# A change to a kernel

A Trainium2 kernel in raw Bass. Each change is traced through the code before it is run; then its result is given, and at the end why.

## The inputs

From the reference program:

~~~python
kernel_name = 'mk_recurrent_d1_jaxref_r8_78c6a6'
~~~

The reference program's inputs, by name, type and shape:

~~~text
L0_attn_h: float32 [4, 512, 128]
L0_attn_Wq: float32 [128, 1024]
L0_attn_Wk: float32 [128, 1024]
L0_attn_Wv: float32 [128, 1024]
L0_attn_Wo: float32 [1024, 128]
L0_attn_gamma: float32 [128]
L0_attn_beta: float32 [128]
L0_ffn_router_w: float32 [8, 128]
L0_ffn_gate_w: float32 [8, 352, 128]
L0_ffn_up_w: float32 [8, 352, 128]
L0_ffn_down_w: float32 [8, 128, 352]
~~~

## The kernel

This version passes the check below. Parts that the changes do not touch are left out, as marked.

~~~python
from contextlib import ExitStack
import concourse.bass as bass
from concourse import mybir
F32 = mybir.dt.float32
F32R = mybir.dt.float32r
I32, U32 = mybir.dt.int32, mybir.dt.uint32
ALU = mybir.AluOpType
ACT = mybir.ActivationFunctionType
AX_X = mybir.AxisListType.X
P = 128
D = 128
BATCH, SEQ = 4, 512
TOKENS = BATCH * SEQ
TILES = TOKENS // P
BT = SEQ // P
GROUPS = TILES // BT
HEADS, DH = 16, 64
PAIRS = HEADS // 2
UNITS = BATCH * PAIRS
SCALE = 1.0 / DH ** 0.5
LN_EPS = 1e-5
EXPERTS, INTER = 8, 352
STEPS = 4
CHOICES = 2
PICKS = CHOICES * TOKENS
SLOTS = (PICKS + (P - 1) * EXPERTS) // P + 1
ROW = D + 2
CHUNKS = [128, 128, 96]
NC = len(CHUNKS)
A, B = 0, 1
def program(nc, x_in, wqkv_in, wo_in, gamma_in, beta_in, router_in, gate_up_in, down_in, out):
    ctx = ExitStack()
    with ctx:
        def sb(name, shape, dt=F32):
            return ctx.enter_context(nc.sbuf_tensor(name, shape, dt))
        def sem(name):
            return ctx.enter_context(nc.semaphore(name))
# ... lines 38 to 43 left out
        xnT = tokens_t[:, 0:TOKENS]
        x_unit = tokens_t[:, TOKENS:].rearrange("p (s t) -> p s t", s=2)
        ident = sb("ident", [P, P])
        gamma = sb("gamma", [P, D])
        beta = sb("beta", [P, D])
# ... lines 49 to 55 left out
        router = sb("router", [D, EXPERTS])
# ... lines 57 to 62 left out
        before = sb("before", [P, P])
# ... lines 64 to 79 left out
        down = sb("down", [P, EXPERTS, NC, D])
        down_flat = down[:].rearrange("p e c d -> p (e c d)")
        rows = sb("rows", [P, 4, D])
        rows_meta = sb("rows_meta", [P, SLOTS, 2])
# ... lines 84 to 87 left out
        wqkv = sb("wqkv", [D, PAIRS, 3, P])
        wqk_split = sb("wqk_split", [D, PAIRS, 2, 2, P], F32R)
        wo = sb("wo", [P, PAIRS, D])
        wo_flat = wo[:].rearrange("p a d -> p (a d)")
        w_unit = sb("w_unit", [D, 2, 2, 2, P], F32R)
        q_hi = sb("q_hi", [P, SEQ], F32R)
        q_lo = sb("q_lo", [P, SEQ], F32R)
        k_hi = sb("k_hi", [P, SEQ], F32R)
        k_lo = sb("k_lo", [P, SEQ], F32R)
        q_stack = sb("q_stack", [P, 2, 2, SEQ], F32R)
        k_hi_stack = sb("k_hi_stack", [P, 2, 2, SEQ], F32R)
        k_lo_stack = sb("k_lo_stack", [P, 2, 2, SEQ], F32R)
# ... lines 100 to 109 left out
        up_w = tokens_t[:, 0:EXPERTS * INTER]
        late = sb("late", [P, 2 * 2 * BT * SEQ])
        probsT = late[:].rearrange("p (s h j i) -> p s h j i", s=2, h=2, j=BT)
        blank = late[:, 0:SLOTS * ROW].rearrange("p (i c) -> p i c", c=ROW)
        picked = late[:, 0:TILES * CHOICES * D].rearrange("p (t k d) -> p t k d", k=CHOICES, d=D)
        attnT = sb("attnT", [P, SEQ])
        bank = [ctx.enter_context(nc.psum_tensor(f"bank{i}", [P, SEQ], F32)) for i in range(3)]
        score = ctx.enter_context(nc.psum_tensor("score", [P, BT, SEQ], F32))
        extra = ctx.enter_context(nc.psum_tensor("extra", [P, SEQ], F32))
        misc = [bank[0], bank[1]]
        tr_bank = [bank[2], extra]
        logits_bank, order_bank = bank[2], extra
# ... lines 122 to 125 left out
        sorted_rows = nc.dram_tensor("sorted_rows", [SLOTS * P, ROW], F32).ap()
        results = nc.dram_tensor("results", [PICKS + SLOTS * P, D], F32).ap()
        x_loaded = [sem(f"x_loaded{g}") for g in range(GROUPS)]
        router_loaded, const_loaded, wqkv_loaded, wo_loaded = sem("router_loaded"), sem("const_loaded"), sem("wqkv_loaded"), sem("wo_loaded")
        gate_up_loaded, down_loaded, meta_loaded = sem("gate_up_loaded"), sem("down_loaded"), sem("meta_loaded")
        rows_loaded = [sem(f"rows_loaded{s}") for s in range(4)]
        returned = [sem(f"returned{s}") for s in range(4)]
# ... lines 133 to 135 left out
        xnT_ready, xnT_hi_ready, xnT_f32_ready, xnT_lo_ready = sem("xnT_ready"), sem("xnT_hi_ready"), sem("xnT_f32_ready"), sem("xnT_lo_ready")
        logits_ready, shifted_ready, router_exp_ready, route_step = sem("logits_ready"), sem("shifted_ready"), sem("router_exp_ready"), sem("route_step")
        wqk_hi_ready, wqk_lo_ready = sem("wqk_hi_ready"), sem("wqk_lo_ready")
# ... lines 139 to 141 left out
        blank_step, blank_ready, blank_moved, scattered, staged_ready = sem("blank_step"), sem("blank_ready"), sem("blank_moved"), sem("scattered"), sem("staged_ready")
# ... lines 143 to 145 left out
        product_ready, result_ready, index_ready = sem("product_ready"), sem("result_ready"), sem("index_ready")
        z_copied, summed_ready, gate_silu_ready = sem("z_copied"), sem("summed_ready"), sem("gate_silu_ready")
        unit_loaded = [sem("unit_loaded0"), sem("unit_loaded1")]
        stack_loaded = [sem("stack_loaded0"), sem("stack_loaded1")]
        q_ready, k_ready, v_ready = sem("q_ready"), sem("k_ready"), sem("v_ready")
        q_hi_ready, q_lo_ready, k_hi_ready, k_lo_ready, v_copied = (
            sem("q_hi_ready"), sem("q_lo_ready"), sem("k_hi_ready"), sem("k_lo_ready"), sem("v_copied"))
# ... lines 153 to 160 left out
        def group(t, g):
            return t[:, bass.ds(g * BT, BT), :] if not isinstance(g, int) else t[:, g * BT:(g + 1) * BT, :]
        def cols(t, g, n):
            return t[:, bass.ds(g * n, n)] if not isinstance(g, int) else t[:, g * n:(g + 1) * n]
        def columns(t, at, n):
            return t[:, bass.ds(at, n)] if not isinstance(at, int) else t[:, at:at + n]
        def spread(t, n):
            return t.unsqueeze(2).to_broadcast([t.shape[0], t.shape[1], n])
# ... lines 169 to 177 left out
        def over_tiles(eng, body):
            for s in range(4):
                body(s, s, 0)
            with eng.Fori(1, SLOTS // 4 - 1) as j:
                for s in range(4):
                    body(4 * j + s, s, j)
            for s in range(4):
                body(SLOTS - 4 + s, s, SLOTS // 4 - 1)
        def is_first(u):
            return isinstance(u, int) and u == 0
        def from_unit(u, n):
            return not isinstance(u, int) or u >= n
        def is_last(u, n):
            return isinstance(u, int) and u == n - 1
        @block.sync
        def _(sp):
            for g in range(GROUPS):
                sp.dma_start(group(x, g), group(x_in, g)).then_inc(x_loaded[g], 16)
            sp.dma_start(router[:], router_in).then_inc(router_loaded, 16)
            sp.dma_start(wqkv[:], wqkv_in).then_inc(wqkv_loaded, 16)
            sp.wait_ge(blank_ready, 1)
            sp.dma_start(sorted_rows.rearrange("(i p) c -> p i c", p=P), blank).then_inc(blank_moved, 16)
            sp.dma_start(wo[:], wo_in).then_inc(wo_loaded, 16)
            for c in range(NC):
                sp.dma_start(down[0:CHUNKS[c], :, c, :], down_in.rearrange("(e i) d -> i e d", e=EXPERTS)
                             [c * P:c * P + CHUNKS[c], :, :]).then_inc(down_loaded, 16)
            sp.dma_start(gamma[:], gamma_in.partition_broadcast(P)).then_inc(const_loaded, 16)
            sp.dma_start(beta[:], beta_in.partition_broadcast(P)).then_inc(const_loaded, 16)
            def load_unit(u, slot):
                b, pair = u // PAIRS, u % PAIRS
                if isinstance(u, int):
                    w_src, x_src = wqk_split[:, pair], xnT[:, b * SEQ:(b + 1) * SEQ]
                else:
                    w_src = wqk_split[:, bass.ds(pair, 1)].rearrange("p o a s c -> p (o a) s c")
                    x_src = xnT[:, bass.ds(b * SEQ, SEQ)]
                if not isinstance(u, int) or u >= 2:
                    sp.wait_ge(v_ready, u - 1)
                sp.dma_start(w_unit[:, slot].bitcast(F32), w_src.bitcast(F32)).then_inc(unit_loaded[slot], 16)
                sp.dma_start(x_unit[:, slot, :], x_src).then_inc(unit_loaded[slot], 16)
            def stack_unit(u, slot):
                for ready, src, stacks in ((q_hi_ready, q_hi, [q_stack[0:DH, slot]]),
                                           (q_lo_ready, q_lo, [q_stack[DH:P, slot]]),
                                           (k_hi_ready, k_hi, [k_hi_stack[0:DH, slot], k_hi_stack[DH:P, slot]]),
                                           (k_lo_ready, k_lo, [k_lo_stack[0:DH, slot], k_lo_stack[DH:P, slot]])):
                    sp.wait_ge(ready, u + 1)
                    for dst in stacks:
                        for h in (A, B):
                            sp.dma_start(dst[:, h, :].bitcast(F32), src[h * DH:(h + 1) * DH, :].bitcast(F32)).then_inc(stack_loaded[slot], 16)
            sp.wait_ge(wqk_lo_ready, 1)
            sp.wait_ge(xnT_f32_ready, GROUPS)
            load_unit(0, 0)
            load_unit(1, 1)
            stack_unit(0, 0)
            stack_unit(1, 1)
            with sp.Fori(0, UNITS // 2 - 1) as i:
                load_unit(2 * i + 2, 0)
                stack_unit(2 * i + 2, 0)
                load_unit(2 * i + 3, 1)
                stack_unit(2 * i + 3, 1)
            sp.wait_ge(v_ready, UNITS)
            for part, w in ((0, gate_w), (1, up_w)):
                sp.dma_start(w.rearrange("p (e n) -> p e n", e=EXPERTS), gate_up_in.rearrange("e p n -> p e n")[:, :, part * INTER:(part + 1) * INTER])\
                    .then_inc(gate_up_loaded, 16)
            sp.wait_ge(scattered, 16 * (PICKS // P))
            def load_rows(i, s, j):
                if from_unit(i, 4):
                    sp.wait_ge(rows_t_ready, i - 3)
                src = sorted_rows[i * P:(i + 1) * P, 0:D] if isinstance(i, int) else sorted_rows[bass.ds(i * P, P), 0:D]
                sp.dma_start(rows[:, s, :], src).then_inc(rows_loaded[s], 16)
                if is_last(i, 4):
                    sp.dma_start(rows_meta[:], sorted_rows.rearrange("(i p) c -> p i c", p=P)[:, :, D:ROW])\
                        .then_inc(meta_loaded, 16)
            over_tiles(sp, load_rows)
            for s in range(4):
                sp.wait_ge(returned[s], 16 * (SLOTS // 4))
            by_token = results[0:PICKS, :].rearrange("(t p k) d -> p t k d", p=P, k=CHOICES)
            for g in range(GROUPS):
                sp.dma_start(picked[:, g * BT:(g + 1) * BT], by_token[:, g * BT:(g + 1) * BT]).then_inc(picked_loaded[g], 16)
            for g in range(GROUPS):
                sp.wait_ge(fin_ready, g + 1)
                sp.dma_start(group(out, g), group(z, g)).then_inc(stored, 16)
            sp.wait_ge(stored, 16 * GROUPS)
        @block.gpsimd
        def _(pool):
# ... lines 262 to 271 left out
            for e in range(EXPERTS):
                nc.gpsimd.memset(rank[:, :, e], float(EXPERTS - e)).then_inc(consts_ready, 1)
            nc.gpsimd.memset(ones[:], 1.0).then_inc(order_consts, 1)
            pool.wait_ge(order_consts, 1)
            nc.gpsimd.affine_select(out=before[:], in_=ones[:], compare_op=ALU.is_gt, fill=0.0,
                                    base=0, pattern=[[1, P]], channel_multiplier=-1).then_inc(order_consts, 1)
            nc.gpsimd.iota(order_int[:, 0:TILES], pattern=[[P, TILES]], base=0, channel_multiplier=0).then_inc(order_consts, 1)
            nc.gpsimd.iota(order_int[:, TILES:], pattern=[[1, SLOTS]], base=0, channel_multiplier=0).then_inc(order_consts, 1)
            nc.gpsimd.iota(meta[:, :, :, 0].bitcast(U32), pattern=[[CHOICES * P, TILES], [1, CHOICES]], base=0,
                           channel_multiplier=CHOICES).then_inc(order_consts, 1)
            pool.wait_ge(order_consts, 4)
            nc.gpsimd.tensor_copy(order[:], order_int[:]).then_inc(order_float, 1)
            nc.gpsimd.memset(blank, 0.0).then_inc(blank_step, 1)
            pool.wait_ge(blank_step, 1)
            nc.gpsimd.iota(blank[:, :, D].bitcast(U32), pattern=[[P, SLOTS]], base=PICKS, channel_multiplier=1)\
                .then_inc(blank_ready, 1)
            def normalise(n, kind, half):
                pool.wait_ge(inv_ready, n + 1)
                pool.sem_inc(pool_turn, 1)
                for it in (2 * half, 2 * half + 1):
                    nc.gpsimd.tensor_scalar(probs[:, kind, it, :], probs[:, kind, it, :],
                                            inv_sum[:, kind, it:it + 1], 1.0, ALU.mult, ALU.mult)\
                        .then_inc(probs_ready, 1)
            def scatter_tokens(t, k):
                u = CHOICES * t + k
                nc.gpsimd.tensor_copy(staged[:, 0:D], xn[:, bass.ds(t, 1), :].rearrange("p o d -> p (o d)"))\
                    .then_inc(staged_ready, 1)
                nc.gpsimd.tensor_copy(staged[:, D:ROW], meta[:, bass.ds(t, 1), k, :].rearrange("p o c -> p (o c)"))\
                    .then_inc(staged_ready, 1)
                nc.gpsimd.tensor_copy(staged_position[:], position_int[:, bass.ds(u, 1)]).then_inc(staged_ready, 1)
                pool.wait_ge(staged_ready, 3 * (u + 1))
                pool.sem_inc(pool_turn, 1)
                nc.gpsimd.indirect_dma_start(out=sorted_rows, out_offset=bass.IndirectOffsetOnAxis(ap=staged_position[:], axis=0),
                                             in_=staged[:], in_offset=None, bounds_check=SLOTS * P - 1)\
                    .then_inc(scattered, 16)
            with pool.Fori(0, TILES) as t:
                for k in range(CHOICES):
                    n = STEPS * (CHOICES * t + k)
                    normalise(n, A, 0)
                    normalise(n + 1, A, 1)
                    pool.wait_ge(positions_ready, 1)
                    pool.wait_ge(blank_moved, 16)
                    scatter_tokens(t, k)
                    normalise(n + 2, B, 0)
                    normalise(n + 3, B, 1)
                    pool.wait_ge(scattered, 16 * (CHOICES * t + k + 1))
                    pool.sem_inc(pool_turn, 1)
            def return_rows(i, s, j):
                if s == 0 and not isinstance(i, int):
                    pool.wait_ge(fin_var_ready, j)
                    pool.sem_inc(pool_turn, 1)
                    nc.gpsimd.tensor_tensor(rstd[:, 0:2], var_eps[:, 0:2], minus_half[:, 0:2], ALU.pow)\
# ... lines 324 to 329 left out
                if is_first(i):
                    pool.wait_ge(meta_loaded, 16)
                nc.gpsimd.tensor_copy(rows_index[:, s:s + 1], index.bitcast(U32)).then_inc(index_ready, 1)
                pool.wait_ge(index_ready, i + 1)
                pool.wait_ge(result_ready, i + 1)
                pool.sem_inc(pool_turn, 1)
                nc.gpsimd.indirect_dma_start(out=results, out_offset=bass.IndirectOffsetOnAxis(ap=rows_index[:, s:s + 1], axis=0),
                                             in_=result[:, s, :], in_offset=None, bounds_check=PICKS + SLOTS * P - 1)\
                    .then_inc(returned[s], 16)
            over_tiles(pool, return_rows)
        @block.scalar
        def _(act):
            for g in range(GROUPS):
                act.wait_ge(xnT_ready, g + 1)
                nc.scalar.activation(cols(xnT_hi, g, SEQ), score[:, g, :], ACT.Copy).then_inc(xnT_hi_ready, 1)
                nc.scalar.activation(cols(xnT, g, SEQ), score[:, g, :], ACT.Copy).then_inc(xnT_f32_ready, 1)
            act.wait_ge(wqkv_loaded, 16)
            nc.scalar.activation(wqk_split[:, :, :, 0, :], wqkv[:, :, 0:2, :], ACT.Copy).then_inc(wqk_hi_ready, 1)
            def copy_hi(u, ready, b, hi, hi_ready):
                act.wait_ge(ready, u + 1)
                nc.scalar.activation(hi[:], misc[b][:], ACT.Copy).then_inc(hi_ready, 1)
            def exps(n, kind, half):
                act.wait_ge(bias_ready, n + 1)
                if from_unit(n, STEPS):
                    act.wait_ge(probsT_ready, 2 * (n - STEPS + 1))
                for it in (2 * half, 2 * half + 1):
                    nc.scalar.activation(probs[:, kind, it, :], score[:, it, :], ACT.Exp,
                                         bias=exp_bias[:, kind, it:it + 1], scale=SCALE,
                                         accum_out=exp_sum[:, kind, it:it + 1]).then_inc(exp_ready, 1)
            def copy_probsT(n, u, slot, kind, half):
                if kind == A and half == 0 and from_unit(u, 2):
                    act.wait_ge(attn_ready, u - 1)
                it = 2 * half
                act.wait_ge(probsT_ready, 2 * n + 1)
                nc.scalar.activation(probsT[:, slot, kind, :, it * P:(it + 1) * P],
                                     tr_bank[0][:].rearrange("p (j i) -> p j i", i=P), ACT.Copy)\
                    .then_inc(copied_by_act, 1)
            def copy_attn(u, slot):
                act.wait_ge(attn_ready, u + 1)
                nc.scalar.activation(attnT[:], misc[PV_BANK[slot]][:], ACT.Copy).then_inc(attn_copied, 1)
            copy_hi(0, q_ready, Q_BANK[0], q_hi, q_hi_ready)
            copy_hi(0, k_ready, K_BANK[0], k_hi, k_hi_ready)
            act.wait_ge(shifted_ready, 1)
            nc.scalar.activation(prob[:], left[:], ACT.Exp).then_inc(router_exp_ready, 1)
            def unit(u, slot, turn):
                nxt, n = 1 - slot, STEPS * u
                if from_unit(u, 2):
                    copy_attn(u - 2, slot)
                if not is_last(u, UNITS):
                    act.wait_ge(stack_loaded[slot], 16 * STACK_DMAS * (turn + 1))
                    copy_hi(u + 1, q_ready, Q_BANK[nxt], q_hi, q_hi_ready)
                exps(n, A, 0)
                if from_unit(u, 1):
                    copy_probsT(n - 2, u - 1, nxt, B, 0)
                if not is_last(u, UNITS):
                    copy_hi(u + 1, k_ready, K_BANK[nxt], k_hi, k_hi_ready)
                if from_unit(u, 1):
                    copy_probsT(n - 1, u - 1, nxt, B, 1)
                exps(n + 1, A, 1)
                if is_first(u):
                    act.wait_ge(blank_moved, 16)
                    nc.scalar.activation(z[:], xn[:], ACT.Copy).then_inc(z_copied, 1)
                copy_probsT(n, u, slot, A, 0)
                exps(n + 2, B, 0)
                copy_probsT(n + 1, u, slot, A, 1)
                exps(n + 3, B, 1)
# ... lines 396 to 419 left out
        def _(dve):
            def scale_group(g):
                dve.wait_ge(rstd_ready, g + 1)
                for t in range(BT):
                    tile = g * BT + t
                    last = nc.vector.tensor_scalar(xn[:, tile, :], x[:, tile, :], first_mean_var[:, g, t, 0:1],
                                                   first_rstd[:, tile:tile + 1], ALU.subtract, ALU.mult)
                last.then_inc(xn_ready, 1)
            for g in range(GROUPS):
                dve.wait_ge(x_loaded[g], 16)
                for t in range(BT):
                    last = nc.vector.bn_stats(stats[:, t, :], x[:, g * BT + t, :])
                last.then_inc(stat_step, 1)
                dve.wait_ge(stat_step, 2 * g + 1)
                for t in range(BT):
                    last = nc.vector.bn_aggr(first_mean_var[:, g, t, :], stats[:, t, :])
                last.then_inc(stat_step, 1)
                dve.wait_ge(stat_step, 2 * g + 2)
                if g >= 1:
                    dve.wait_ge(rstd_ready, g)
                nc.vector.tensor_scalar(var_eps[:], first_mean_var[:, g, :, 1], 1.0, LN_EPS, ALU.mult, ALU.add)\
                    .then_inc(var_ready, 1)
                if g >= 1:
                    scale_group(g - 1)
            scale_group(GROUPS - 1)
            for g in range(GROUPS):
                dve.wait_ge(xnT_f32_ready, g + 1)
                nc.vector.tensor_tensor(cols(xnT_lo, g, SEQ), score[:, g, :], cols(xnT_hi, g, SEQ).bitcast(F32),
                                        ALU.subtract).then_inc(xnT_lo_ready, 1)
            dve.wait_ge(wqk_hi_ready, 1)
            nc.vector.tensor_tensor(wqk_split[:, :, :, 1, :], wqkv[:, :, 0:2, :],
                                    wqk_split[:, :, :, 0, :].bitcast(F32), ALU.subtract).then_inc(wqk_lo_ready, 1)
            step = [0]
            def link(instruction):
                step[0] += 1
                instruction.then_inc(route_step, 1)
                dve.wait_ge(route_step, step[0])
            lg = logits_bank[:, 0:TILES * EXPERTS].rearrange("p (t e) -> p t e", e=EXPERTS)
            dve.wait_ge(logits_ready, 1)
            link(nc.vector.reduce_max(best[:], lg, AX_X))
            nc.vector.tensor_tensor(left[:], lg, spread(best[:], EXPERTS), ALU.subtract).then_inc(shifted_ready, 1)
            def pick(values, out):
                link(nc.vector.reduce_max(best[:], values, AX_X))
                link(nc.vector.tensor_tensor(eq[:], values, spread(best[:], EXPERTS), ALU.is_equal))
                link(nc.vector.tensor_tensor(eq[:], eq[:], rank[:], ALU.mult))
                link(nc.vector.reduce_max(best[:], eq[:], AX_X))
                link(nc.vector.tensor_tensor(out, eq[:], spread(best[:], EXPERTS), ALU.is_equal))
# ... lines 467 to 512 left out
                link(nc.vector.reduce_sum(expert_of[:], above[:], AX_X))
                nc.vector.tensor_scalar(expert_int[:], expert_of[:], float(EXPERTS - 1), None, ALU.min)\
                    .then_inc(experts_ready, 1)
            def copy_lo(u, ready_hi, hi, lo, lo_ready, b):
                dve.wait_ge(ready_hi, u + 1)
                nc.vector.tensor_tensor(lo[:], misc[b][:], hi[:].bitcast(F32), ALU.subtract).then_inc(lo_ready, 1)
            def maxima(n, kind, half):
                its = slice(2 * half, 2 * half + 2)
                dve.wait_ge(scores_ready, 2 * (n + 1))
                nc.vector.reduce_max(row_max[:, kind, its], score[:, its, :], AX_X).then_inc(max_ready, 1)
                dve.wait_ge(max_ready, n + 1)
                nc.vector.tensor_scalar(exp_bias[:, kind, its], row_max[:, kind, its], -SCALE, None, ALU.mult)\
                    .then_inc(bias_ready, 1)
            def inverse(n, kind, half):
                its = slice(2 * half, 2 * half + 2)
                dve.wait_ge(exp_ready, 2 * (n + 1))
                nc.vector.reciprocal(inv_sum[:, kind, its], exp_sum[:, kind, its]).then_inc(inv_ready, 1)
            def copy_v(u, slot):
                dve.wait_ge(v_ready, u + 1)
                nc.vector.tensor_copy(v_unit[:, slot].rearrange("p t c -> p (t c)"), misc[V_BANK[slot]][:])\
                    .then_inc(v_copied, 1)
            def copy_probsT(n, u, slot, kind, half):
                if kind == A and half == 0 and from_unit(u, 2):
                    dve.wait_ge(attn_ready, u - 1)
                it = 2 * half + 1
                dve.wait_ge(probsT_ready, 2 * n + 2)
                nc.vector.tensor_copy(probsT[:, slot, kind, :, it * P:(it + 1) * P],
                                      tr_bank[1][:].rearrange("p (j i) -> p j i", i=P)).then_inc(copied_by_dve, 1)
            def add_proj(u, slot):
                dve.wait_ge(proj_ready, u + 1)
                to = group(z, u // PAIRS)
                nc.vector.tensor_tensor(to, misc[PROJ_BANK[slot]][:].rearrange("p (t d) -> p t d", d=D), to, ALU.add)\
                    .then_inc(proj_added, 1)
            copy_lo(0, q_hi_ready, q_hi, q_lo, q_lo_ready, Q_BANK[0])
            copy_lo(0, k_hi_ready, k_hi, k_lo, k_lo_ready, K_BANK[0])
            route()
            def unit(u, slot, turn):
                nxt, n = 1 - slot, STEPS * u
                if from_unit(u, 1):
                    inverse(n - 1, B, 1)
                maxima(n, A, 0)
                if not is_last(u, UNITS):
                    copy_lo(u + 1, q_hi_ready, q_hi, q_lo, q_lo_ready, Q_BANK[nxt])
                if from_unit(u, 1):
                    copy_probsT(n - 2, u - 1, nxt, B, 0)
                inverse(n, A, 0)
                maxima(n + 1, A, 1)
                if not is_last(u, UNITS):
                    copy_lo(u + 1, k_hi_ready, k_hi, k_lo, k_lo_ready, K_BANK[nxt])
                if is_first(u):
                    sort()
                copy_v(u, slot)
                if from_unit(u, 1):
                    copy_probsT(n - 1, u - 1, nxt, B, 1)
                inverse(n + 1, A, 1)
                maxima(n + 2, B, 0)
                if from_unit(u, 2):
                    add_proj(u - 2, slot)
                if is_first(u):
                    dve.wait_ge(z_copied, 1)
                copy_probsT(n, u, slot, A, 0)
                inverse(n + 2, B, 0)
                maxima(n + 3, B, 1)
                copy_probsT(n + 1, u, slot, A, 1)
# ... lines 577 to 663 left out
        def _(pe):
            def split_matmul(dst, w_hi, w_lo, m_hi, m_lo):
                nc.tensor.matmul(dst, w_hi, m_hi, start=True, stop=False)
                nc.tensor.matmul(dst, w_hi, m_lo, start=False, stop=False)
                return nc.tensor.matmul(dst, w_lo, m_hi, start=False, stop=True)
            pe.wait_ge(ident_ready, 1)
            for g in range(GROUPS):
                pe.wait_ge(xn_ready, g + 1)
                for t in range(BT):
                    last = nc.tensor.transpose(score[:, g, t * P:(t + 1) * P], xn[:, g * BT + t, :], ident[:])
                last.then_inc(xnT_ready, 1)
            pe.wait_ge(router_loaded, 16)
            pe.wait_ge(xnT_f32_ready, GROUPS)
            for t in range(TILES):
                last = nc.tensor.matmul(logits_bank[:, t * EXPERTS:(t + 1) * EXPERTS], xnT[:, t * P:(t + 1) * P],
                                        router[:], start=True, stop=True)
            last.then_inc(logits_ready, 1)
            def early(value):
                if not isinstance(value, int):
                    pe.compute_val(value)
                return value
            def project(u, slot, turn, part, b, ready, at):
                if part == 0:
                    pe.wait_ge(unit_loaded[slot], 32 * (turn + 1))
                w = w_unit[:, slot, part]
                split_matmul(misc[b][:], w[:, 0, :], w[:, 1, :], columns(xnT_hi, at, SEQ), columns(xnT_lo, at, SEQ))\
                    .then_inc(ready, 1)
            def project_v(u, slot, b, at):
                w = columns(wqkv_flat, at, P)
                for jt in range(BT):
                    last = nc.tensor.matmul(misc[b][:, jt * P:(jt + 1) * P], x_unit[:, slot, jt * P:(jt + 1) * P], w,
                                            start=True, stop=True)
                last.then_inc(v_ready, 1)
            def scores(n, kind, half, slot, turn):
                if kind == A and half == 0:
                    pe.wait_ge(stack_loaded[slot], 16 * STACK_DMAS * (turn + 1))
                if from_unit(n, 2):
                    pe.wait_ge(exp_ready, 2 * (n - 1))
                for it in (2 * half, 2 * half + 1):
                    q = q_stack[:, slot, kind, it * P:(it + 1) * P]
                    nc.tensor.matmul(score[:, it, :], q, k_hi_stack[:, slot, kind, :], start=True, stop=False)
                    nc.tensor.matmul(score[:, it, :], q, k_lo_stack[:, slot, kind, :], start=False, stop=True)\
                        .then_inc(scores_ready, 1)
            def transposes(n, kind, half):
                if is_first(n):
                    pe.wait_ge(order_read, 1)
                for j, copied in ((0, copied_by_act), (1, copied_by_dve)):
                    it = 2 * half + j
                    pe.wait_ge(probs_ready, 2 * n + j + 1)
                    if from_unit(n, 1):
                        pe.wait_ge(copied, n)
                    for jt in range(BT):
                        last = nc.tensor.transpose(tr_bank[j][:, jt * P:(jt + 1) * P],
                                                   probs[:, kind, it, jt * P:(jt + 1) * P], ident[:])
                    last.then_inc(probsT_ready, 1)
            def attend(u, slot, key_tiles):
# ... lines 720 to 728 left out
                if key_tiles[-1] == BT - 1:
                    last.then_inc(attn_ready, 1)
            def out_project(u, b, at):
                pe.wait_ge(attn_copied, u + 1)
                w = columns(wo_flat, at, D)
                for it in range(BT):
                    last = nc.tensor.matmul(misc[b][:, it * D:(it + 1) * D], attnT[:, it * P:(it + 1) * P], w,
                                            start=True, stop=True)
                last.then_inc(proj_ready, 1)
            pe.wait_ge(wo_loaded, 16)
            pe.wait_ge(xnT_lo_ready, GROUPS)
            project(0, 0, 0, 0, Q_BANK[0], q_ready, 0)
            project(0, 0, 0, 1, K_BANK[0], k_ready, 0)
            def count():
                pe.wait_ge(order_consts, 2)
                pe.wait_ge(running_ready, 1)
                ranks, counts = order_bank[:, 0:TILES * EXPERTS], order_bank[:, TILES * EXPERTS:(TILES + 1) * EXPERTS]
                nc.tensor.matmul(ranks, before[:], both[:].rearrange("p t e -> p (t e)"), start=True, stop=False)
                nc.tensor.matmul(ranks, ones[:], left[:].rearrange("p t e -> p (t e)"), start=False, stop=True)
                nc.tensor.matmul(counts, ones[:], running[:, 1, TILES - 1, :], start=True, stop=True)\
                    .then_inc(order_counted, 1)
            def unit(u, slot, turn):
                more = not is_last(u, UNITS)
                nxt, n = 1 - slot, STEPS * u
                next_tokens = early((u + 1) // PAIRS * SEQ)
                v_weights = early(u % PAIRS * (3 * P) + 2 * P)
                out_weights = early((u - 2) % PAIRS * D) if from_unit(u, 2) else None
                scores(n, A, 0, slot, turn)
                if more:
                    if is_first(u):
                        pe.wait_ge(k_lo_ready, 1)
                    project(u + 1, nxt, turn + slot, 0, Q_BANK[nxt], q_ready, next_tokens)
                    if from_unit(u, 2):
                        pe.wait_ge(attn_copied, u - 1)
                    else:
                        pe.wait_ge(*((v_copied, 1) if u else (q_lo_ready, 1)))
                    project(u + 1, nxt, turn + slot, 1, K_BANK[nxt], k_ready, next_tokens)
                if is_first(u):
                    count()
                if from_unit(u, 1):
                    transposes(n - 2, B, 0)
                scores(n + 1, A, 1, slot, turn)
                if more:
                    pe.wait_ge(q_lo_ready, u + 2)
                else:
                    pe.wait_ge(proj_added, u - 2)
                project_v(u, slot, V_BANK[slot], v_weights)
                if from_unit(u, 1):
                    transposes(n - 1, B, 1)
                scores(n + 2, B, 0, slot, turn)
                if from_unit(u, 2):
                    if more:
                        pe.wait_ge(k_lo_ready, u + 2)
                    out_project(u - 2, PROJ_BANK[slot], out_weights)
                transposes(n, A, 0)
                if from_unit(u, 1):
                    pe.wait_ge(v_copied, u + 1)
                    attend(u - 1, nxt, (0, 1))
                scores(n + 3, B, 1, slot, turn)
                transposes(n + 1, A, 1)
                if from_unit(u, 1):
                    attend(u - 1, nxt, (2, 3))
            over_units(pe, unit)
            transposes(STEPS * UNITS - 2, B, 0)
            transposes(STEPS * UNITS - 1, B, 1)
            out_project(UNITS - 2, PROJ_BANK[0], (UNITS - 2) % PAIRS * D)
# ... lines 795 to 846 left out
            pe.wait_ge(gate_up_loaded, 32)
            pe.wait_ge(down_loaded, 16 * NC)
            over_tiles(pe, tile)
            down_product(SLOTS - 2, 0, early(expert(SLOTS - 2) * (NC * D)))
            transpose_hidden(SLOTS - 1, 1)
            down_product(SLOTS - 1, 1, early(expert(SLOTS - 1) * (NC * D)))
Q_BANK = [1, 0]
K_BANK = [0, 1]
V_BANK = [0, 1]
PROJ_BANK = [1, 0]
PV_BANK = [1, 0]
STACK_DMAS = 12
LN_STEPS = 4
def kernel(L0_attn_h, L0_attn_Wq, L0_attn_Wk, L0_attn_Wv, L0_attn_Wo, L0_attn_gamma, L0_attn_beta,
           L0_ffn_router_w, L0_ffn_gate_w, L0_ffn_up_w, L0_ffn_down_w):
# ... lines 862 to 864 left out
    def tiles(a):
        return np.asarray(a).reshape(TILES, P, D).transpose(1, 0, 2)
    def pairs(w):
        return np.asarray(w).reshape(D, PAIRS, P)
    arrays = {
# ... lines 870 to 880 left out
    args = [nc.dram_tensor(name, a.shape, mybir.dt.from_np(a.dtype), kind="ExternalInput").ap()
            for name, a in arrays.items()]
    out = nc.dram_tensor("out", (P, TILES, D), F32, kind="ExternalOutput").ap()
# ... lines 884 to 888 left out
~~~

## The check

Each version is built for the chip and then run in the instruction-level simulator with its race detector on. The run must end, and the outputs must be finite and agree with the reference within bounds. A version can fail by a data race, a semaphore race, a deadlock, NaN or inf, wrong values, a read of memory that it has not written, or a refusal by the build. The simulator fills memory that was never written with NaN and refuses most reads of bytes that still belong to an earlier tile.

## Change 1, to the kernel above

~~~diff
--- before.py
+++ after.py
@@ -20,6 +20,7 @@
 SCALE = 1.0 / DH ** 0.5
 LN_EPS = 1e-5
 EXPERTS, INTER = 8, 352
+SPLITS = [slice(0, 2), slice(2, PAIRS)]
 STEPS = 4
 CHOICES = 2
 PICKS = CHOICES * TOKENS
@@ -110,7 +111,6 @@
         up_w = tokens_t[:, 0:EXPERTS * INTER]
         late = sb("late", [P, 2 * 2 * BT * SEQ])
         probsT = late[:].rearrange("p (s h j i) -> p s h j i", s=2, h=2, j=BT)
-        blank = late[:, 0:SLOTS * ROW].rearrange("p (i c) -> p i c", c=ROW)
         picked = late[:, 0:TILES * CHOICES * D].rearrange("p (t k d) -> p t k d", k=CHOICES, d=D)
         attnT = sb("attnT", [P, SEQ])
         bank = [ctx.enter_context(nc.psum_tensor(f"bank{i}", [P, SEQ], F32)) for i in range(3)]
@@ -126,7 +126,8 @@
         sorted_rows = nc.dram_tensor("sorted_rows", [SLOTS * P, ROW], F32).ap()
         results = nc.dram_tensor("results", [PICKS + SLOTS * P, D], F32).ap()
         x_loaded = [sem(f"x_loaded{g}") for g in range(GROUPS)]
-        router_loaded, const_loaded, wqkv_loaded, wo_loaded = sem("router_loaded"), sem("const_loaded"), sem("wqkv_loaded"), sem("wo_loaded")
+        router_loaded, const_loaded, wo_loaded = sem("router_loaded"), sem("const_loaded"), sem("wo_loaded")
+        wqkv_loaded = [sem("wqkv_loaded0"), sem("wqkv_loaded1")]
         gate_up_loaded, down_loaded, meta_loaded = sem("gate_up_loaded"), sem("down_loaded"), sem("meta_loaded")
         rows_loaded = [sem(f"rows_loaded{s}") for s in range(4)]
         returned = [sem(f"returned{s}") for s in range(4)]
@@ -146,7 +147,7 @@
         product_ready, result_ready, index_ready = sem("product_ready"), sem("result_ready"), sem("index_ready")
         z_copied, summed_ready, gate_silu_ready = sem("z_copied"), sem("summed_ready"), sem("gate_silu_ready")
         unit_loaded = [sem("unit_loaded0"), sem("unit_loaded1")]
-        stack_loaded = [sem("stack_loaded0"), sem("stack_loaded1")]
+        stack_loaded = [[sem(f"stack_loaded{slot}{kind}") for kind in "AB"] for slot in range(2)]
         q_ready, k_ready, v_ready = sem("q_ready"), sem("k_ready"), sem("v_ready")
         q_hi_ready, q_lo_ready, k_hi_ready, k_lo_ready, v_copied = (
             sem("q_hi_ready"), sem("q_lo_ready"), sem("k_hi_ready"), sem("k_lo_ready"), sem("v_copied"))
@@ -193,16 +194,10 @@
         def _(sp):
             for g in range(GROUPS):
                 sp.dma_start(group(x, g), group(x_in, g)).then_inc(x_loaded[g], 16)
-            sp.dma_start(router[:], router_in).then_inc(router_loaded, 16)
-            sp.dma_start(wqkv[:], wqkv_in).then_inc(wqkv_loaded, 16)
-            sp.wait_ge(blank_ready, 1)
-            sp.dma_start(sorted_rows.rearrange("(i p) c -> p i c", p=P), blank).then_inc(blank_moved, 16)
-            sp.dma_start(wo[:], wo_in).then_inc(wo_loaded, 16)
-            for c in range(NC):
-                sp.dma_start(down[0:CHUNKS[c], :, c, :], down_in.rearrange("(e i) d -> i e d", e=EXPERTS)
-                             [c * P:c * P + CHUNKS[c], :, :]).then_inc(down_loaded, 16)
-            sp.dma_start(gamma[:], gamma_in.partition_broadcast(P)).then_inc(const_loaded, 16)
-            sp.dma_start(beta[:], beta_in.partition_broadcast(P)).then_inc(const_loaded, 16)
+            for part, pairs in enumerate(SPLITS):
+                sp.dma_start(wqkv[:, pairs], wqkv_in[:, pairs]).then_inc(wqkv_loaded[part], 16)
+                if part == 0:
+                    sp.dma_start(router[:], router_in).then_inc(router_loaded, 16)
             def load_unit(u, slot):
                 b, pair = u // PAIRS, u % PAIRS
                 if isinstance(u, int):
@@ -215,20 +210,41 @@
                 sp.dma_start(w_unit[:, slot].bitcast(F32), w_src.bitcast(F32)).then_inc(unit_loaded[slot], 16)
                 sp.dma_start(x_unit[:, slot, :], x_src).then_inc(unit_loaded[slot], 16)
             def stack_unit(u, slot):
-                for ready, src, stacks in ((q_hi_ready, q_hi, [q_stack[0:DH, slot]]),
-                                           (q_lo_ready, q_lo, [q_stack[DH:P, slot]]),
-                                           (k_hi_ready, k_hi, [k_hi_stack[0:DH, slot], k_hi_stack[DH:P, slot]]),
-                                           (k_lo_ready, k_lo, [k_lo_stack[0:DH, slot], k_lo_stack[DH:P, slot]])):
-                    sp.wait_ge(ready, u + 1)
-                    for dst in stacks:
-                        for h in (A, B):
-                            sp.dma_start(dst[:, h, :].bitcast(F32), src[h * DH:(h + 1) * DH, :].bitcast(F32)).then_inc(stack_loaded[slot], 16)
+                sp.wait_ge(q_hi_ready, u + 1)
+                for h in (A, B):
+                    def move(dst, src):
+                        sp.dma_start(dst[:, h, :].bitcast(F32), src[h * DH:(h + 1) * DH, :].bitcast(F32))\
+                            .then_inc(stack_loaded[slot][h], 16)
+                    move(q_stack[0:DH, slot], q_hi)
+                    if h == A:
+                        sp.wait_ge(q_lo_ready, u + 1)
+                    move(q_stack[DH:P, slot], q_lo)
+                    if h == A:
+                        sp.wait_ge(k_hi_ready, u + 1)
+                    move(k_hi_stack[0:DH, slot], k_hi)
+                    move(k_hi_stack[DH:P, slot], k_hi)
+                    if h == A:
+                        sp.wait_ge(k_lo_ready, u + 1)
+                    move(k_lo_stack[0:DH, slot], k_lo)
+                    move(k_lo_stack[DH:P, slot], k_lo)
             sp.wait_ge(wqk_lo_ready, 1)
-            sp.wait_ge(xnT_f32_ready, GROUPS)
+            sp.wait_ge(xnT_f32_ready, 1)
             load_unit(0, 0)
             load_unit(1, 1)
             stack_unit(0, 0)
+            sp.wait_ge(blank_ready, 1)
+            by_place = sorted_rows.rearrange("(i p) c -> p i c", p=P)
+            sp.dma_start(by_place[:, :, 0:D], rows[:, 0:1, :].to_broadcast([P, SLOTS, D])).then_inc(blank_moved, 16)
+            sp.dma_start(by_place[:, :, D:ROW], rows_meta[:]).then_inc(blank_moved, 16)
             stack_unit(1, 1)
+            sp.dma_start(wo[:], wo_in).then_inc(wo_loaded, 16)
+            for c in range(NC):
+                sp.dma_start(down[0:CHUNKS[c], :, c, :], down_in.rearrange("(e i) d -> i e d", e=EXPERTS)
+                             [c * P:c * P + CHUNKS[c], :, :]).then_inc(down_loaded, 16)
+            sp.dma_start(gamma[:], gamma_in.partition_broadcast(P)).then_inc(const_loaded, 16)
+            sp.dma_start(beta[:], beta_in.partition_broadcast(P)).then_inc(const_loaded, 16)
+            sp.wait_ge(wqk_lo_ready, len(SPLITS))
+            sp.wait_ge(xnT_f32_ready, GROUPS)
             with sp.Fori(0, UNITS // 2 - 1) as i:
                 load_unit(2 * i + 2, 0)
                 stack_unit(2 * i + 2, 0)
@@ -245,7 +261,7 @@
                 src = sorted_rows[i * P:(i + 1) * P, 0:D] if isinstance(i, int) else sorted_rows[bass.ds(i * P, P), 0:D]
                 sp.dma_start(rows[:, s, :], src).then_inc(rows_loaded[s], 16)
                 if is_last(i, 4):
-                    sp.dma_start(rows_meta[:], sorted_rows.rearrange("(i p) c -> p i c", p=P)[:, :, D:ROW])\
+                    sp.dma_start(rows_meta[:], by_place[:, :, D:ROW])\
                         .then_inc(meta_loaded, 16)
             over_tiles(sp, load_rows)
             for s in range(4):
@@ -281,9 +297,10 @@
                            channel_multiplier=CHOICES).then_inc(order_consts, 1)
             pool.wait_ge(order_consts, 4)
             nc.gpsimd.tensor_copy(order[:], order_int[:]).then_inc(order_float, 1)
-            nc.gpsimd.memset(blank, 0.0).then_inc(blank_step, 1)
+            nc.gpsimd.memset(rows[:, 0, :], 0.0)
+            nc.gpsimd.memset(rows_meta[:], 0.0).then_inc(blank_step, 1)
             pool.wait_ge(blank_step, 1)
-            nc.gpsimd.iota(blank[:, :, D].bitcast(U32), pattern=[[P, SLOTS]], base=PICKS, channel_multiplier=1)\
+            nc.gpsimd.iota(rows_meta[:, :, 0].bitcast(U32), pattern=[[P, SLOTS]], base=PICKS, channel_multiplier=1)\
                 .then_inc(blank_ready, 1)
             def normalise(n, kind, half):
                 pool.wait_ge(inv_ready, n + 1)
@@ -310,7 +327,7 @@
                     normalise(n, A, 0)
                     normalise(n + 1, A, 1)
                     pool.wait_ge(positions_ready, 1)
-                    pool.wait_ge(blank_moved, 16)
+                    pool.wait_ge(blank_moved, 32)
                     scatter_tokens(t, k)
                     normalise(n + 2, B, 0)
                     normalise(n + 3, B, 1)
@@ -339,12 +356,16 @@
             over_tiles(pool, return_rows)
         @block.scalar
         def _(act):
+            def split_hi(part):
+                act.wait_ge(wqkv_loaded[part], 16)
+                pairs = SPLITS[part]
+                nc.scalar.activation(wqk_split[:, pairs, :, 0, :], wqkv[:, pairs, 0:2, :], ACT.Copy)\
+                    .then_inc(wqk_hi_ready, 1)
+            split_hi(0)
             for g in range(GROUPS):
                 act.wait_ge(xnT_ready, g + 1)
                 nc.scalar.activation(cols(xnT_hi, g, SEQ), score[:, g, :], ACT.Copy).then_inc(xnT_hi_ready, 1)
                 nc.scalar.activation(cols(xnT, g, SEQ), score[:, g, :], ACT.Copy).then_inc(xnT_f32_ready, 1)
-            act.wait_ge(wqkv_loaded, 16)
-            nc.scalar.activation(wqk_split[:, :, :, 0, :], wqkv[:, :, 0:2, :], ACT.Copy).then_inc(wqk_hi_ready, 1)
             def copy_hi(u, ready, b, hi, hi_ready):
                 act.wait_ge(ready, u + 1)
                 nc.scalar.activation(hi[:], misc[b][:], ACT.Copy).then_inc(hi_ready, 1)
@@ -369,6 +390,7 @@
                 nc.scalar.activation(attnT[:], misc[PV_BANK[slot]][:], ACT.Copy).then_inc(attn_copied, 1)
             copy_hi(0, q_ready, Q_BANK[0], q_hi, q_hi_ready)
             copy_hi(0, k_ready, K_BANK[0], k_hi, k_hi_ready)
+            split_hi(1)
             act.wait_ge(shifted_ready, 1)
             nc.scalar.activation(prob[:], left[:], ACT.Exp).then_inc(router_exp_ready, 1)
             def unit(u, slot, turn):
@@ -376,9 +398,13 @@
                 if from_unit(u, 2):
                     copy_attn(u - 2, slot)
                 if not is_last(u, UNITS):
-                    act.wait_ge(stack_loaded[slot], 16 * STACK_DMAS * (turn + 1))
+                    if is_first(u):
+                        exps(n, A, 0)
+                    for kind in (A, B):
+                        act.wait_ge(stack_loaded[slot][kind], 16 * STACK_DMAS * (turn + 1))
                     copy_hi(u + 1, q_ready, Q_BANK[nxt], q_hi, q_hi_ready)
-                exps(n, A, 0)
+                if not is_first(u):
+                    exps(n, A, 0)
                 if from_unit(u, 1):
                     copy_probsT(n - 2, u - 1, nxt, B, 0)
                 if not is_last(u, UNITS):
@@ -387,7 +413,6 @@
                     copy_probsT(n - 1, u - 1, nxt, B, 1)
                 exps(n + 1, A, 1)
                 if is_first(u):
-                    act.wait_ge(blank_moved, 16)
                     nc.scalar.activation(z[:], xn[:], ACT.Copy).then_inc(z_copied, 1)
                 copy_probsT(n, u, slot, A, 0)
                 exps(n + 2, B, 0)
@@ -425,7 +450,7 @@
                     last = nc.vector.tensor_scalar(xn[:, tile, :], x[:, tile, :], first_mean_var[:, g, t, 0:1],
                                                    first_rstd[:, tile:tile + 1], ALU.subtract, ALU.mult)
                 last.then_inc(xn_ready, 1)
-            for g in range(GROUPS):
+            def statistics(g):
                 dve.wait_ge(x_loaded[g], 16)
                 for t in range(BT):
                     last = nc.vector.bn_stats(stats[:, t, :], x[:, g * BT + t, :])
@@ -439,23 +464,39 @@
                     dve.wait_ge(rstd_ready, g)
                 nc.vector.tensor_scalar(var_eps[:], first_mean_var[:, g, :, 1], 1.0, LN_EPS, ALU.mult, ALU.add)\
                     .then_inc(var_ready, 1)
-                if g >= 1:
-                    scale_group(g - 1)
-            scale_group(GROUPS - 1)
-            for g in range(GROUPS):
+            def tokens_lo(g):
                 dve.wait_ge(xnT_f32_ready, g + 1)
                 nc.vector.tensor_tensor(cols(xnT_lo, g, SEQ), score[:, g, :], cols(xnT_hi, g, SEQ).bitcast(F32),
                                         ALU.subtract).then_inc(xnT_lo_ready, 1)
-            dve.wait_ge(wqk_hi_ready, 1)
-            nc.vector.tensor_tensor(wqk_split[:, :, :, 1, :], wqkv[:, :, 0:2, :],
-                                    wqk_split[:, :, :, 0, :].bitcast(F32), ALU.subtract).then_inc(wqk_lo_ready, 1)
+            def split_lo(part):
+                dve.wait_ge(wqk_hi_ready, part + 1)
+                pairs = SPLITS[part]
+                nc.vector.tensor_tensor(wqk_split[:, pairs, :, 1, :], wqkv[:, pairs, 0:2, :],
+                                        wqk_split[:, pairs, :, 0, :].bitcast(F32), ALU.subtract).then_inc(wqk_lo_ready, 1)
+            statistics(0)
+            statistics(1)
+            scale_group(0)
+            statistics(2)
+            scale_group(1)
+            split_lo(0)
+            tokens_lo(0)
+            statistics(3)
+            scale_group(2)
+            scale_group(3)
+            for g in range(1, GROUPS):
+                tokens_lo(g)
             step = [0]
             def link(instruction):
                 step[0] += 1
                 instruction.then_inc(route_step, 1)
                 dve.wait_ge(route_step, step[0])
+            def copy_lo(u, ready_hi, hi, lo, lo_ready, b):
+                dve.wait_ge(ready_hi, u + 1)
+                nc.vector.tensor_tensor(lo[:], misc[b][:], hi[:].bitcast(F32), ALU.subtract).then_inc(lo_ready, 1)
+            copy_lo(0, q_hi_ready, q_hi, q_lo, q_lo_ready, Q_BANK[0])
+            copy_lo(0, k_hi_ready, k_hi, k_lo, k_lo_ready, K_BANK[0])
             lg = logits_bank[:, 0:TILES * EXPERTS].rearrange("p (t e) -> p t e", e=EXPERTS)
-            dve.wait_ge(logits_ready, 1)
+            dve.wait_ge(logits_ready, GROUPS)
             link(nc.vector.reduce_max(best[:], lg, AX_X))
             nc.vector.tensor_tensor(left[:], lg, spread(best[:], EXPERTS), ALU.subtract).then_inc(shifted_ready, 1)
             def pick(values, out):
@@ -513,9 +554,6 @@
                 link(nc.vector.reduce_sum(expert_of[:], above[:], AX_X))
                 nc.vector.tensor_scalar(expert_int[:], expert_of[:], float(EXPERTS - 1), None, ALU.min)\
                     .then_inc(experts_ready, 1)
-            def copy_lo(u, ready_hi, hi, lo, lo_ready, b):
-                dve.wait_ge(ready_hi, u + 1)
-                nc.vector.tensor_tensor(lo[:], misc[b][:], hi[:].bitcast(F32), ALU.subtract).then_inc(lo_ready, 1)
             def maxima(n, kind, half):
                 its = slice(2 * half, 2 * half + 2)
                 dve.wait_ge(scores_ready, 2 * (n + 1))
@@ -539,12 +577,13 @@
                 nc.vector.tensor_copy(probsT[:, slot, kind, :, it * P:(it + 1) * P],
                                       tr_bank[1][:].rearrange("p (j i) -> p j i", i=P)).then_inc(copied_by_dve, 1)
             def add_proj(u, slot):
+                if is_first(u):
+                    dve.wait_ge(z_copied, 1)
                 dve.wait_ge(proj_ready, u + 1)
                 to = group(z, u // PAIRS)
                 nc.vector.tensor_tensor(to, misc[PROJ_BANK[slot]][:].rearrange("p (t d) -> p t d", d=D), to, ALU.add)\
                     .then_inc(proj_added, 1)
-            copy_lo(0, q_hi_ready, q_hi, q_lo, q_lo_ready, Q_BANK[0])
-            copy_lo(0, k_hi_ready, k_hi, k_lo, k_lo_ready, K_BANK[0])
+            split_lo(1)
             route()
             def unit(u, slot, turn):
                 nxt, n = 1 - slot, STEPS * u
@@ -568,8 +607,6 @@
                 maxima(n + 2, B, 0)
                 if from_unit(u, 2):
                     add_proj(u - 2, slot)
-                if is_first(u):
-                    dve.wait_ge(z_copied, 1)
                 copy_probsT(n, u, slot, A, 0)
                 inverse(n + 2, B, 0)
                 maxima(n + 3, B, 1)
@@ -666,18 +703,22 @@
                 nc.tensor.matmul(dst, w_hi, m_hi, start=True, stop=False)
                 nc.tensor.matmul(dst, w_hi, m_lo, start=False, stop=False)
                 return nc.tensor.matmul(dst, w_lo, m_hi, start=False, stop=True)
+            def logits(g):
+                pe.wait_ge(xnT_f32_ready, g + 1)
+                for t in range(g * BT, (g + 1) * BT):
+                    last = nc.tensor.matmul(logits_bank[:, t * EXPERTS:(t + 1) * EXPERTS], xnT[:, t * P:(t + 1) * P],
+                                            router[:], start=True, stop=True)
+                last.then_inc(logits_ready, 1)
             pe.wait_ge(ident_ready, 1)
             for g in range(GROUPS):
                 pe.wait_ge(xn_ready, g + 1)
                 for t in range(BT):
                     last = nc.tensor.transpose(score[:, g, t * P:(t + 1) * P], xn[:, g * BT + t, :], ident[:])
                 last.then_inc(xnT_ready, 1)
-            pe.wait_ge(router_loaded, 16)
-            pe.wait_ge(xnT_f32_ready, GROUPS)
-            for t in range(TILES):
-                last = nc.tensor.matmul(logits_bank[:, t * EXPERTS:(t + 1) * EXPERTS], xnT[:, t * P:(t + 1) * P],
-                                        router[:], start=True, stop=True)
-            last.then_inc(logits_ready, 1)
+                if g == 0:
+                    pe.wait_ge(router_loaded, 16)
+                else:
+                    logits(g - 1)
             def early(value):
                 if not isinstance(value, int):
                     pe.compute_val(value)
@@ -695,8 +736,8 @@
                                             start=True, stop=True)
                 last.then_inc(v_ready, 1)
             def scores(n, kind, half, slot, turn):
-                if kind == A and half == 0:
-                    pe.wait_ge(stack_loaded[slot], 16 * STACK_DMAS * (turn + 1))
+                if half == 0:
+                    pe.wait_ge(stack_loaded[slot][kind], 16 * STACK_DMAS * (turn + 1))
                 if from_unit(n, 2):
                     pe.wait_ge(exp_ready, 2 * (n - 1))
                 for it in (2 * half, 2 * half + 1):
@@ -735,10 +776,10 @@
                     last = nc.tensor.matmul(misc[b][:, it * D:(it + 1) * D], attnT[:, it * P:(it + 1) * P], w,
                                             start=True, stop=True)
                 last.then_inc(proj_ready, 1)
-            pe.wait_ge(wo_loaded, 16)
-            pe.wait_ge(xnT_lo_ready, GROUPS)
+            pe.wait_ge(xnT_lo_ready, 1)
             project(0, 0, 0, 0, Q_BANK[0], q_ready, 0)
             project(0, 0, 0, 1, K_BANK[0], k_ready, 0)
+            logits(GROUPS - 1)
             def count():
                 pe.wait_ge(order_consts, 2)
                 pe.wait_ge(running_ready, 1)
@@ -757,6 +798,7 @@
                 if more:
                     if is_first(u):
                         pe.wait_ge(k_lo_ready, 1)
+                        pe.wait_ge(xnT_lo_ready, GROUPS)
                     project(u + 1, nxt, turn + slot, 0, Q_BANK[nxt], q_ready, next_tokens)
                     if from_unit(u, 2):
                         pe.wait_ge(attn_copied, u - 1)
@@ -788,6 +830,8 @@
                 transposes(n + 1, A, 1)
                 if from_unit(u, 1):
                     attend(u - 1, nxt, (2, 3))
+                if is_last(u, 2):
+                    pe.wait_ge(wo_loaded, 16)
             over_units(pe, unit)
             transposes(STEPS * UNITS - 2, B, 0)
             transposes(STEPS * UNITS - 1, B, 1)
@@ -855,7 +899,7 @@
 V_BANK = [0, 1]
 PROJ_BANK = [1, 0]
 PV_BANK = [1, 0]
-STACK_DMAS = 12
+STACK_DMAS = 6
 LN_STEPS = 4
 def kernel(L0_attn_h, L0_attn_Wq, L0_attn_Wk, L0_attn_Wv, L0_attn_Wo, L0_attn_gamma, L0_attn_beta,
            L0_ffn_router_w, L0_ffn_gate_w, L0_ffn_up_w, L0_ffn_down_w):
~~~

### Trace

1. Hunks in order.
- `SPLITS` added: pairs 0:2 and 2:8.
- `blank` view of `late` removed.
- `wqkv_loaded` becomes two semaphores, `stack_loaded` two by two.
- SP head: `wqkv` in two DMAs, `router` between them; the blank, `wo`, `down`, `gamma` and `beta` DMAs move later.
- SP: `stack_unit` runs per head; early waits drop to 1; the blank comes from `rows` and `rows_meta`; waits for 2 and `GROUPS` stand before the loop. `by_place` is reused for `meta_loaded`.
- Pool: memsets and iota go to `rows`, `rows_meta`; `blank_moved` 32.
- ACT: `split_hi(0)` first, `split_hi(1)` after `copy_hi`; unit 0 runs `exps` before the stack waits; the `blank_moved` wait goes.
- DVE: `statistics`, `scale_group`, `tokens_lo`, `split_lo` interleaved; `copy_lo(0)` earlier; `logits_ready` wait is 4; `z_copied` wait moved.
- PE: `logits(g)` interleaved; `stack_loaded` per kind; `wo_loaded` and `xnT_lo_ready` waits moved; `STACK_DMAS` 6.

2. Start-up order, looking for a cycle. DVE: statistics 0, 1, scale 0, statistics 2, scale 1, `split_lo(0)`, `tokens_lo(0)`, statistics 3, scale 2, scale 3. `split_lo(0)` waits `wqk_hi_ready` 1, from ACT's first instruction, which waits only for the DMA of `wqkv[:, 0:2]`. `tokens_lo(0)` waits `xnT_f32_ready` 1, from ACT after `xnT_ready` 1, from PE after `xn_ready` 1 and `ident_ready`. `scale_group(0)` already stands in front. PE at g=1 needs `xn_ready` 2 (scale 1, in front), then `logits(0)` needs `xnT_f32_ready` 1. At g=2 it needs scale 2, after `tokens_lo(0)`, which is already satisfiable. `router_loaded` depends on no engine. No cycle.

3. `statistics(g)` keeps its stat values 2g+1, 2g+2 and `rstd_ready` g before rewriting `var_eps`; the calls still run in order 0..3, so the semaphore arithmetic is unchanged.

4. Logits. `logits(0..2)` run inside the transposes, `logits(3)` after the two projections. Each increments once, total 4; DVE waits `GROUPS` = 4. Do the writes meet readers in `bank[2]`? Transposes go to `score`, projections to banks 1 and 0, and the first read of `lg` is behind the wait for 4. Every logits matmul is a one-instruction group, so clearing bits harms no open accumulation.

5. First projection. PE waits `xnT_lo_ready` 1 and `unit_loaded[0]` 32. Columns 0:512 of `xnT_hi` and `xnT_lo` are group 0, both written by then. SP's `load_unit(0)` and `load_unit(1)` read pairs 0 and 1, inside split 0 and covered by `wqk_lo_ready` 1, and `xnT[:, 0:512]`, covered by `xnT_f32_ready` 1. Unit 2 reads pair 2 and is behind `wqk_lo_ready` 2. Project_v for pair p uses `wqkv`; for pairs 0 and 1 the chain is `wqkv_loaded[0]`, ACT, DVE, SP, `unit_loaded`. Later pairs pass through the second split in the same way.

6. Could scores overwrite `score` banks before `tokens_lo` has read them? `scores(0)` writes banks 0 and 1 after `stack_loaded[0][A]` reaches 96. That needs the DMA of `q_lo`, issued after `q_lo_ready` 1, and DVE's `copy_lo(0, ...)` follows `tokens_lo(3)`. Closed for all four banks. The ACT reads precede them through `xnT_f32_ready`.

7. Stacks. Per head: `q_hi`, `q_lo`, `k_hi` twice, `k_lo` twice = 6, times 16 = 96. Both kinds fill. Head A meets all four ready waits before head B starts. In the loop, slot 0 turn 1 needs 192 per kind. Can unit u+2 increments meet unit u's B wait early? `stack_unit(u+2)` waits `q_hi_ready` u+3, behind `project(u+2)` in PE unit u+1, after PE's B wait and scores of unit u. No. The same chain protects stacks still being read.

8. ACT overwrites `q_hi` only after both kinds reached 96*(turn+1), so every source DMA is complete; `k_hi` and, through `q_hi_ready`, `q_lo` and `k_lo` follow.

9. Unit 0 reordered: ACT `exps(0)` needs `bias_ready` 1 from `maxima(0)`, which follows `route()`. Its exp comes from ACT after `shifted_ready` 1, incremented before `split_lo(1)`. DVE issues `maxima(0)` before `copy_lo(1)`, so ACT is not waited on in a circle. `split_lo(1)` needs `wqk_hi_ready` 2, and `split_hi(1)` stands before ACT's `shifted_ready` wait.

10. The SP tail: after `stack_unit(0, 0)` it waits `blank_ready`, which Pool reaches after its own constants and the four `var_ready` increments of DVE's `statistics`. Lines 262 to 271 are left out. `stack_unit(1, 1)` needs `q_hi_ready` 2, from PE's `project(1)` behind `k_lo_ready` 1 and `xnT_lo_ready` 4. Both come. Pool's wait for 32 in turn 0 is met by two DMAs that wait on nothing of Pool's later work.

11. Blank contents. SLOTS = 5112 // 128 + 1 = 40. Source `rows[:, 0:1, :]` becomes [128, 40, 128] with a zero step in a source, which the Trainium skill's DMA page allows. Destination `by_place[:, :, 0:D]` matches. The meta part is [128, 40, 2]. Together they write all 130 columns. `rows_meta[:, :, 0]` receives PICKS + 128i + p, as before.

12. The memset of `rows[:, 0, :]` has no increment. Is it ordered before the DMA? The next memset increments `blank_step`. The Trainium skill's GPSIMD page says a core starts the next instruction after its own share of the last and completion needs all eight cores; so completion of the second memset implies the first. Then iota, `blank_ready`, SP.

13. `rows` and `rows_meta` are rewritten by SP loads after `scattered` 16*32; each scatter follows `blank_moved` 32. Closed. `late` now has no blank, so the removed ACT wait and DVE wait guard nothing in `probsT`.

14. `z`: `add_proj(u - 2, slot)` starts at u = 2. `over_units` is left out; if u is a register there, `is_first` is false and no `z_copied` wait appears. Is z ordered still? ACT writes `z` in unit 0, then `copy_attn(0)` in unit 2 increments `attn_copied`; PE's `out_project(0)` waits for it; `proj_ready` reaches DVE. ScalarE is strict FIFO by the Trainium skill's PSUM page, and `tokens_lo` already relies on `xnT_f32_ready` to cover the earlier ACT write of `xnT_hi`. Ordered either way.

15. `wo_loaded`: `is_last(u, 2)` is u == 1. The printed `(v_copied, 1) if u else` branch is for u 0 and 1 as integers, and unit 2 holds the first `out_project`. SP issues `wo` after `stack_unit(1, 1)`, which waits on PE unit 0 work only, so no hang. `down` is waited for at 48 later; the wait on `const_loaded` is in omitted code and its count of 32 is unchanged.

16. Could earlier writes hit `x` through an alias, since `tokens_lo(0)` and `load_unit` may now precede scale 3? The allocations of `x` and `xnT_lo` are left out; printed lines show none.

17. Forecast: no fault found. The riskiest new access is DVE's read of `z`, closed by the `attn_copied` increment behind the copy to `z`. The remaining doubt is omitted aliasing.

Verdict before the run: it passes the check (chance of passing: 82 in 100).

### Result

The version passed the check.

## Why change 1 passed

A near version deadlocked:

~~~text
DeadlockException: Deadlock detected!
simulate(): machine quiescent with 22 timeline(s) still parked — deadlock:
  core 0 I-1133: parked on SemWait { wait: SyncWait { sync_type: semaphore, id: 176, ant_name: Some("q_hi_ready"), wait_mode: sem_ge_imm, wait_value: Some(2), wait_reg: None }, receive_overhead_ns: 7 }
  core 0 I-1820: parked on SemWait { wait: SyncWait { sync_type: semaphore, id: 106, ant_name: Some("wo_loaded"), wait_mode: sem_ge_imm, wait_value: Some(16), wait_reg: None }, receive_overhead_ns: 12 }
[cut]
~~~

From that version to this one:

~~~diff
--- before.py
+++ after.py
@@ -800,5 +800,4 @@
                         pe.wait_ge(k_lo_ready, 1)
                         pe.wait_ge(xnT_lo_ready, GROUPS)
-                        pe.wait_ge(wo_loaded, 16)
                     project(u + 1, nxt, turn + slot, 0, Q_BANK[nxt], q_ready, next_tokens)
                     if from_unit(u, 2):
@@ -832,4 +831,6 @@
                 if from_unit(u, 1):
                     attend(u - 1, nxt, (2, 3))
+                if is_last(u, 2):
+                    pe.wait_ge(wo_loaded, 16)
             over_units(pe, unit)
             transposes(STEPS * UNITS - 2, B, 0)
~~~

The change moves the `wo` DMA behind `stack_unit(1, 1)` on SP, so PE must not wait for `wo_loaded` before it has done the work that `stack_unit(1, 1)` needs. That call waits for `q_hi_ready` 2. ACT gives it in `copy_hi(u + 1, q_ready, ...)` of unit 0, after `q_ready` 2, which PE gives in `project(u + 1, ...)` of unit 0.

This version waits only at the end of unit 1, under `if is_last(u, 2):`. By then PE has issued the Q and K projections of unit 1, and SP can reach `sp.dma_start(wo[:], wo_in)`. The first reader, `out_project(u - 2, ...)`, comes in unit 2, so `wo` is also loaded in time.

The near version has `pe.wait_ge(wo_loaded, 16)` before that projection in unit 0. Its message shows one instruction parked on `q_hi_ready` at 2 (I-1133) and one on `wo_loaded` at 16 (I-1820). It names no engine. In the printed code only PE waits for `wo_loaded`, while both SP's `stack_unit(1, 1)` and DVE's `copy_lo(u + 1, q_hi_ready, ...)` of unit 0 wait for `q_hi_ready` at 2, so I-1133 may be either; both are held by the same missing ACT copy. PE waits for the DMA, SP for ACT, ACT for PE: a cycle on every schedule. The cycle is read from the code's in-order streams, and the two parked waits in the message agree with it. The same cycle on a chip was not run.

The trace in hindsight. Step 15 decided it: it places `wo` after `stack_unit(1, 1)`, the wait at u == 1 and the first `out_project` in unit 2. Its words "waits on PE unit 0 work only" are right about which PE work is needed but incomplete: the four ready semaphores are raised by ACT and DVE copies in unit 0, which follow PE's projections; the absence of a hang still follows. Step 15's count for `const_loaded` rests on a left-out wait; only its two increments of 16 are printed. Steps 10, 14, 15 and 16 lean on left-out lines. The pass settles, for the simulator, the aliasing doubt of step 16 and the integer units assumed in step 15. Step 17 ranks the `z` read first, whereas the near run points to `wo_loaded`.

To carry over. When a DMA is moved later on its issuing queue, list the waits now in front of it and trace each back to its producer. Every wait for that DMA must stand after the work those producers need, and the wait that guards a reader of its data must stand before that reader.
